# A change to a kernel

A Trainium2 kernel in Tile for eight cores. Each change is traced through the code before it is run; then its result is given, and at the end why.

## The inputs

From the reference program:

~~~python
kernel_name = 'mk_xattn_ffn_d1_seqx_r8_9eff33'
~~~

The reference program's inputs, by name, type and shape, before any split over the cores:

~~~text
x: bfloat16 [4, 256, 256]
ctx_512: bfloat16 [4, 256, 64]
L0_xattn_W0: bfloat16 [8, 64, 32]
L0_xattn_a_self0: bfloat16 [8, 32]
L0_xattn_a_neigh0: bfloat16 [8, 32]
L0_xattn_b0: bfloat16 [8, 32]
L0_xattn_W1: bfloat16 [8, 256, 32]
L0_xattn_a_self1: bfloat16 [8, 32]
L0_xattn_a_neigh1: bfloat16 [8, 32]
L0_xattn_b1: bfloat16 [8, 32]
L0_ffn_attn_norm_w: bfloat16 [256]
L0_ffn_q_w: bfloat16 [2048, 256]
L0_ffn_k_w: bfloat16 [512, 256]
L0_ffn_v_w: bfloat16 [512, 256]
L0_ffn_o_w: bfloat16 [256, 2048]
L0_ffn_q_norm_w: bfloat16 [128]
L0_ffn_k_norm_w: bfloat16 [128]
L0_ffn_ffn_norm_w: bfloat16 [256]
L0_ffn_gate_w: bfloat16 [8, 256]
L0_ffn_wg: bfloat16 [8, 176, 256]
L0_ffn_wu: bfloat16 [8, 176, 256]
L0_ffn_wd: bfloat16 [8, 256, 176]
~~~

## The kernel

This version passes the check below. Parts that the changes do not touch are left out, as marked.

~~~python
import numpy as np
import ml_dtypes
import concourse.bass as bass
from concourse import mybir, dve_ops
from concourse.replica_groups import get_dma_mask_from_physical, logical_to_physical_core_id
from concourse.libnrt import PhysicalAddress
F = mybir.dt.float32
BF = mybir.dt.bfloat16
H16 = mybir.dt.float16
AF = mybir.ActivationFunctionType
ALU = mybir.AluOpType
AX = mybir.AxisListType
def input_shard_spec():
    b = ("core_a", "core_b")
    return {
        "x": (b, "hbm", None),
        "ctx_512": (b, None, None),
        "L0_ffn_q_w": ("hbm", None),
        "L0_ffn_k_w": ("hbm", None),
        "L0_ffn_v_w": ("hbm", None),
        "L0_ffn_o_w": (None, "hbm"),
    }
def _tables():
    freqs = 1.0 / 1000000.0 ** (np.arange(0, 128, 2, dtype=np.float32) / 128)
    ang = np.outer(np.arange(256, dtype=np.float32), freqs).astype(np.float32)
    cos, sin = np.cos(ang), np.sin(ang)
    cT = np.concatenate([cos.T, cos.T], 0)
    sT = np.concatenate([sin.T, sin.T], 0)
    cr = np.concatenate([cos, cos], 1).reshape(2, 128, 128).transpose(1, 0, 2).reshape(128, 256)
    sr = np.concatenate([-sin, sin], 1).reshape(2, 128, 128).transpose(1, 0, 2).reshape(128, 256)
    ident = np.eye(128, dtype=np.float32)
    t = np.arange(128)
    mask = np.where(t[None, :] <= t[:, None], 0.0, -1e30).astype(np.float32)
    iota = np.tile(np.arange(8, dtype=np.float32), (128, 1))
    first = np.concatenate([ident, mask], 1).astype(ml_dtypes.bfloat16)
    return first, np.concatenate([cT, sT, cr, sr, iota], 1).astype(ml_dtypes.bfloat16)
PLAN = [
    ("K0", 0, 0), ("hv", 2, -1), ("K1", 0, 0), ("eps", 2, -1), ("rv", 3, -1), ("ksq0", 1, -1), ("Q0", 0, 2),
    ("kn1", 2, -1), ("Q1", 0, 2), ("kln", 1, -1), ("kn0", 2, -1), ("krope1", 3, -1), ("V", 0, 0), ("kra0", 2, -1),
    ("qcp0", 1, -1), ("ksq1", 1, -1), ("krb0", 2, -1), ("Q2", 0, 2), ("qma0", 2, -1), ("qcp1", 1, -1), ("kd0", 2, -1),
    ("qmb0", 2, -1), ("qcp2", 1, -1), ("krope0", 2, -1), ("qs0", 2, -1), ("ktr0", 0, 0), ("rk1", 3, -1),
    ("qma1", 2, -1), ("Q3", 0, 2), ("kev0", 1, -1), ("qmb1", 2, -1), ("qss0", 0, 2), ("qs1", 2, -1), ("qcp3", 1, -1),
    ("sc0", 0, 0), ("qma2", 2, -1), ("vx", 1, -1), ("kd1", 2, -1), ("sc1", 0, 0), ("qs3", 3, -1), ("mx0", 2, -1),
    ("qss1", 0, 1), ("qn0", 1, -1), ("sc2", 0, 0), ("mx1", 2, -1), ("qn1", 1, -1), ("sc3", 0, 0), ("nm0", 2, -1),
    ("qmb2", 2, -1), ("ex0", 1, -1), ("ktr1", 0, 1), ("mx2", 2, -1), ("nm1", 2, -1), ("mx3", 2, -1), ("kev1", 1, -1),
    ("tr0", 0, 2), ("ex1", 1, -1), ("nm3", 2, -1), ("qs2", 2, -1), ("sc4", 0, 0), ("nm2", 2, -1), ("qma3", 2, -1),
    ("qss2", 0, 1), ("qmb3", 2, -1), ("sc5", 0, 0), ("qn2", 1, -1), ("ae0", 2, -1), ("tr1", 0, 1), ("ex2", 1, -1),
    ("mx5", 2, -1), ("pv0", 0, 2), ("mx4", 2, -1), ("ex3", 1, -1), ("sc6", 0, 0), ("nm5", 2, -1), ("nm4", 2, -1),
    ("ae1", 2, -1), ("tr2", 0, 1), ("ex4", 1, -1), ("rc0", 2, -1), ("mx6", 2, -1), ("sc7", 0, 0), ("ae2", 2, -1),
    ("pv1", 0, 2), ("ex5", 1, -1), ("tr3", 0, 1), ("mx7", 2, -1), ("tr4", 0, 1), ("an0", 2, -1), ("nm7", 2, -1),
    ("ae3", 2, -1), ("pv2", 0, 2), ("nm6", 2, -1), ("ae4", 2, -1), ("tt0", 0, 1), ("ex6", 1, -1), ("rc2", 2, -1),
    ("rc1", 2, -1), ("tr5", 0, 1), ("an1", 2, -1), ("an2", 2, -1), ("ao0", 1, -1), ("pv3", 0, 2), ("ae5", 2, -1),
    ("ex7", 1, -1), ("pv4", 0, 0), ("tt1", 0, 1), ("rc3", 2, -1), ("po0", 0, 0), ("tr6", 0, 1), ("an3", 2, -1),
    ("po1", 0, 0), ("y", 3, -1), ("op0", 0, -1), ("ao1", 2, -1), ("pv5", 0, 2), ("rc4", 2, -1), ("ae6", 2, -1),
    ("tt2", 0, 0), ("tr7", 0, 1), ("op1", 0, -1), ("ao2", 2, -1), ("ae7", 1, -1), ("an4", 2, -1), ("pv6", 0, 2),
    ("tt3", 0, 1), ("rc5", 2, -1), ("op2", 0, -1), ("rc6", 2, -1), ("ao3", 1, -1), ("tt4", 0, 0), ("an6", 2, -1),
    ("ao4", 1, -1), ("an5", 2, -1), ("pde2", 0, 0), ("op3", 0, -1), ("pv7", 0, 2), ("tt5", 0, 1), ("op4", 0, -1),
    ("rc7", 2, -1), ("ao5", 1, -1), ("tt6", 0, 2), ("an7", 2, -1), ("ao6", 1, -1), ("pde1", 0, 0), ("vde1", 2, -1),
    ("vde2", 2, -1), ("tt7", 0, 1), ("op5", 0, -1), ("ao7", 1, -1), ("op6", 0, -1), ("op7", 0, -1),
]
PLAN_E3 = [("pde3", 0, 0), ("vde3", 2, -1)]
PLAN2 = [
    ("hid", 2, -1), ("ha0", 2, -1), ("ha1", 1, -1), ("sq", 2, -1), ("lm", 0, 1), ("pu0", 0, 0), ("mx", 2, -1),
    ("r3", 3, -1), ("pg0", 0, 0), ("ix", 2, -1), ("d2", 2, -1), ("uc0", 1, -1), ("if", 2, -1), ("pu1", 0, 0),
    ("ma", 2, -1), ("xh", 3, -1), ("t1", 1, -1), ("mb", 2, -1), ("pg1", 0, 0), ("th0", 1, -1), ("ms", 2, -1),
    ("md", 2, -1), ("pu2", 0, 0), ("cu", 2, -1), ("uc1", 1, -1), ("us0", 2, -1), ("pg2", 0, 0), ("th1", 1, -1),
    ("pr0", 2, -1), ("pu3", 0, 0), ("us1", 2, -1), ("uc2", 1, -1), ("dl", 2, -1), ("mt0", 0, 2), ("pr1", 2, -1),
    ("th2", 1, -1), ("pg3", 0, 0), ("us2", 2, -1), ("mt1", 0, 2), ("me0", 2, -1), ("t8", 1, -1),
    ("uc3", 1, -1), ("pr2", 2, -1), ("th3", 1, -1), ("ea", 2, -1), ("me1", 2, -1), ("dw0", 0, 1), ("us3", 2, -1),
    ("mt2", 0, 2), ("eb", 2, -1), ("pr3", 2, -1), ("dw1", 0, -1), ("ec", 2, -1), ("me2", 2, -1),
    ("mt3", 0, 2), ("dn", 2, -1), ("dw2", 0, -1), ("dn2", 2, -1), ("me3", 2, -1), ("rd", 2, -1), ("cb", 2, -1),
    ("dw3", 0, -1), ("fo", 2, -1),
]
def kernel(tc, ins, outs):
    nc = tc.nc
    ins = {k: v[tuple(slice(None) for _ in v.shape)] for k, v in ins.items()}
    out = outs[0][:, :, :]
    V, S, G, PE, SP = nc.vector, nc.scalar, nc.gpsimd, nc.tensor, nc.sync
    RG = [list(range(8))]
    t_first, t_rest = _tables()
    const_a = nc.inline_tensor(t_first, name="const_a")
    const_b = nc.inline_tensor(t_rest, name="const_b")
    X = {k.replace("L0_xattn_", "").replace("L0_ffn_", ""): v for k, v in ins.items()}
    with (
        tc.sbuf_pool(name="w", bufs=1) as wp,
        tc.sbuf_pool(name="t", bufs=2) as tp,
        tc.psum_pool(name="ps", bufs=1) as pp,
    ):
        cnt = [0]
        def W(shape, dt=BF, name=None):
            cnt[0] += 1
            return wp.tile(shape, dt, name=name or f"w{cnt[0]}", tag=f"w{cnt[0]}")
        def T(shape, dt, tag, bufs=2):
            return tp.tile(shape, dt, name=tag, tag=tag, bufs=bufs)
        def PZ(shape, dt=F):
            return pp.tile(shape, dt, name="z", tag="z", bufs=4)
        def PB(shape, dt=F):
            return pp.tile(shape, dt, name="b", tag="b", bufs=2)
        def PW(shape, dt=BF):
            return pp.tile(shape, dt, name="wt", tag="wt", bufs=2)
        def PBB(shape):
            return PB(shape, BF)
        def PZ_bf(shape):
            return PZ(shape, BF)
        def ecopy(E, o, i):
            (E.copy if E is S else E.tensor_copy)(o, i)
        S.preload_act_table_set("natural_log_exp_and_others")
        junk = W([128, 256])
        V.memset(junk[:], 0.0)
        ctx = W([128, 2, 128])
        V.memset(ctx[:, :, 64:128], 0.0)
        V.memset(ctx[:, :, 64:65], 1.0)
        W0 = W([128, 8, 32])
        V.memset(W0[64:128], 0.0)
        hsel = W([128, 2], F)
        for arm in tc.SwitchCoreId([mybir.EngineType.DVE]):
            V.memset(hsel[:, 0:1], 1.0 - arm.logical % 2)
            V.memset(hsel[:, 1:2], float(arm.logical % 2))
        SP.dma_start(out=ctx[:, :, 0:64], in_=ins["ctx_512"][0].rearrange("(c p) f -> p c f", p=128))
        ca = W([128, 256])
        S.dma_start(out=ca[:], in_=const_a[:, :])
        ident = ca[:, 0:128]
        maskd = ca[:, 128:256]
        SP.dma_start(out=W0[0:64], in_=X["W0"].rearrange("h f o -> f h o"))
        aas = W([128, 4, 256])
        def aload(eng, i, n, k):
            eng.dma_start(out=aas[0:k, i, :], in_=X[n].flatten().partition_broadcast(k))
        aload(S, 0, "a_self0", 64)
        aload(G, 1, "a_neigh0", 64)
        x_bf = W([128, 256])
        SP.dma_start(out=x_bf[:], in_=ins["x"][0])
        S.dma_start(out=W0[64:65].rearrange("p h o -> p (h o)"), in_=X["b0"].flatten().unsqueeze(0))
        W1 = W([128, 2, 8, 32])
        for c in range(2):
            (S, SP)[c].dma_start(
                out=W1[:, c], in_=X["W1"][:, c * 128 : (c + 1) * 128, :].rearrange("h f o -> f h o")
            )
        aload(G, 2, "a_self1", 128)
        aload(G, 3, "a_neigh1", 128)
        b1 = W([128, 256])
        nws = W([128, 5])
        wkb = W([128, 128])
        cb = W([128, 1032])
        SP.dma_start(out=cb[:], in_=const_b[:, :])
        cT = cb[:, 0:256]
        sT = cb[:, 256:512]
        cr = cb[:, 512:768].rearrange("p (r d) -> p r d", r=2)
        sr = cb[:, 768:1024].rearrange("p (r d) -> p r d", r=2)
        iota8 = cb[:, 1024:1032]
        kw = W([128, 4, 256])
        SP.dma_start(out=kw[:, 0:2], in_=X["k_w"].rearrange("(j p) d -> p j d", p=128))
        SP.dma_start(out=kw[:, 2:4], in_=X["v_w"].rearrange("(j p) d -> p j d", p=128))
        qw = W([128, 8, 256])
        SP.dma_start(out=qw[:], in_=X["q_w"].rearrange("(j p) d -> p j d", p=128))
        ow = W([128, 2, 1024])
        SP.dma_start(out=ow[:], in_=X["o_w"].rearrange("(c p) o -> p c o", p=128))
        SP.dma_start(out=b1[:], in_=X["b1"].flatten().partition_broadcast(128))
        with nc.allow_non_contiguous_dma(reason="small norm weight columns"):
            SP.dma_start(out=nws[:, 0:2], in_=X["attn_norm_w"].rearrange("(c p) -> p c", p=128))
            SP.dma_start(out=nws[:, 4:5], in_=X["q_norm_w"].rearrange("(c p) -> p c", p=128))
            SP.dma_start(out=nws[:, 2:4], in_=X["ffn_norm_w"].rearrange("(c p) -> p c", p=128))
        SP.dma_start(out=wkb[:], in_=X["k_norm_w"].partition_broadcast(128))
        gw = W([8, 256])
        SP.dma_start(out=gw[:], in_=X["gate_w"][:, :])
        wg = W([128, 11, 256])
        SP.dma_start(out=wg[:], in_=X["wg"].flatten_outer_dims().rearrange("(k p) d -> p k d", p=128))
        wu = W([128, 11, 256])
        SP.dma_start(out=wu[:], in_=X["wu"].flatten_outer_dims().rearrange("(k p) d -> p k d", p=128))
        wd = W([128, 2, 8, 176])
        mhalf = W([128, 4], F)
        V.memset(mhalf[:], -0.5)
        eps5 = W([128, 1], F)
        V.memset(eps5[:], 1e-5)
        onec = W([128, 1])
        V.memset(onec[:], 1.0)
        U0 = W([128, 2, 8])
        V.memset(U0[:], 0.0)
        fx = W([128, 2, 8, 33], H16)
        G.memset(fx[:, :, :, 32:33], 1.0)
        fx1 = W([128, 2, 8, 33], H16)
        G.memset(fx1[:, :, :, 32:33], 1.0)
        ev = W([128, 3, 256])
        ev2 = W([128, 4, 256])
        vx = W([128, 2, 2, 129])
        G.memset(vx[:, :, :, 128:129], 1.0)
        avg = W([128, 128])
        G.memset(avg[:], 1.0 / 128)
        U1 = W([128, 2, 2, 8])
        up = W([128, 2, 2, 8, 32], F)
        for i in range(2):
            G.tensor_tensor(
                up[:, i].rearrange("p c h o -> p c (h o)"), W1[:].rearrange("p c h o -> p c (h o)"),
                aas[:, 2 + i, :].unsqueeze(1).to_broadcast([128, 2, 256]), ALU.mult,
            )
        upv = up[:].rearrange("p i c h o -> p (i c h) o")
        for w_ in (16, 8, 4, 2):
            G.tensor_tensor(upv[:, :, 0:w_], upv[:, :, 0:w_], upv[:, :, w_ : 2 * w_], ALU.add)
        u1_done = G.tensor_tensor(
            U1[:].rearrange("p i c h -> p (i c h)"), upv[:, :, 0], upv[:, :, 1], ALU.add
        )
        with tc.issue_after(u1_done.ins):
            G.memset(ev[:], 0.0)
            G.memset(ev2[:], 0.0)
            xm1 = W([128, 256], F)
            G.tensor_scalar(xm1[:], x_bf[:], -1.0, None, ALU.add)
        def rsqrt_act(o, i, bias):
            ln = W([128, o.shape[1]], F)
            S.activation(ln[:], i, AF.Ln, bias=bias)
            S.activation(o, ln[:], AF.Exp, scale=-0.5)
        wkvT = W([128, 2, 512])
        wqT = W([128, 2, 1024])
        owT = W([128, 8, 256])
        wgT = W([128, 2, 1408])
        wuT = W([128, 2, 1408])
        wdT = W([128, 12, 256])
        gT = W([128, 2, 8])
        def tr_kv(c):
            pt = PW([128, 4, 128])
            for j in range(4):
                PE.transpose(pt[:, j, :], kw[:, j, c * 128 : (c + 1) * 128], ident)
            return lambda E: ecopy(E, wkvT[:, c, :], pt[:].rearrange("p j o -> p (j o)"))
        def tr_q(c):
            pt = PW([128, 8, 128])
            for j in range(8):
                PE.transpose(pt[:, j, :], qw[:, j, c * 128 : (c + 1) * 128], ident)
            return lambda E: ecopy(E, wqT[:, c, :], pt[:].rearrange("p j o -> p (j o)"))
        def tr_o(c):
            pt = PW([128, 8, 128])
            for j in range(8):
                PE.transpose(pt[:, j, :], ow[:, c, j * 128 : (j + 1) * 128], ident)
            return lambda E: ecopy(E, owT[:, :, c * 128 : (c + 1) * 128], pt[:])
        def tr_gu(n, PW=PW):
            src, dst = ((wg, wgT), (wu, wuT))[n // 4]
            c = n % 4 // 2
            lo, hi = ((0, 6), (6, 11))[n % 2]
            pt = PW([128, 8, 128])
            for k in range(lo, hi):
                PE.transpose(pt[:, k - lo, :], src[:, k, c * 128 : (c + 1) * 128], ident)
            return lambda E: ecopy(
                E, dst[:, c, lo * 128 : hi * 128], pt[:, 0 : hi - lo, :].rearrange("p k o -> p (k o)")
            )
        wdf = [wd[:, c].rearrange("p e i -> p (e i)") for c in range(2)]
        blocks = [(352 * i + o, w) for i in range(4) for o, w in ((0, 128), (128, 128), (256, 96))]
        def tr_d(i, PW=PW):
            pt = PW([128, 3, 2, 128])
            for k in range(3):
                lo, w = blocks[3 * i + k]
                for c in range(2):
                    PE.transpose(pt[0:w, k, c, :], wdf[c][:, lo : lo + w], ident)
            def ev(E):
                ecopy(E, wdT[:, 3 * i : 3 * i + 2, :], pt[:, 0:2].rearrange("p k c o -> p k (c o)"))
                ecopy(E, wdT[0:96, 3 * i + 2, :], pt[0:96, 2].rearrange("p c o -> p (c o)"))
            return ev
        def tr_g(PW=PW):
            pt = PW([128, 2, 8])
            for c in range(2):
                PE.transpose(pt[:, c, :], gw[:, c * 128 : (c + 1) * 128], ident[0:8, 0:8])
            return lambda E: ecopy(E, gT[:], pt[:])
        def peer(arm, rank):
            ph = logical_to_physical_core_id(arm.logical - arm.logical % 8 + rank, arm.node_id_4)
            pa = PhysicalAddress.from_phys(ph, node_id=arm.node_id_4)
            return pa, get_dma_mask_from_physical(arm.pa.phys, ph)
        def peer_mask(arm, src, dst):
            base_ = arm.logical - arm.logical % 8
            ph = [logical_to_physical_core_id(base_ + r, arm.node_id_4) for r in (src, dst)]
            return get_dma_mask_from_physical(*ph)
        def exchange(full, own):
            with tc.collective(replica_groups=RG, shared_outs=[full[:]], sems=1, alternate_barrier_sems=True) as cc:
                (recv,) = cc.sems
                for arm in tc.SwitchCoreId([mybir.EngineType.Pool]):
                    rank = arm.logical % 8
                    me, m0 = peer(arm, rank)
                    pa, m1 = peer(arm, rank ^ 1)
                    cc.remote_dma_fused(
                        [
                            bass.RemoteDMATransfer(
                                dma_engine_mask=m0 & m1,
                                srcs=[own],
                                dsts=[
                                    bass.Dst(full[:, rank % 2], rid=q.rid, pnc=q.pnc, write_sem=recv.sem)
                                    for q in (pa, me)
                                ],
                            )
                        ]
                    )
                cc.wait_inc(recv, 32, acquire=[full[:]])
        ENG = {mybir.EngineType.PE, mybir.EngineType.Activation, mybir.EngineType.DVE}
        with tc.manual_schedule(engines=ENG):
            def warm(n, k=256):
                if n:
                    ps = PW([128, 256], F)
                    for i in range(n):
                        PE.matmul(ps[:, 0:k], junk[:, 0:128], junk[:, 0:k], start=True, stop=True)
            warm(8)
            ident16 = W([128, 128], H16)
            S.copy(ident16[:], ident)
            cxT = W([128, 2, 128], H16)
            cxo = W([128, 128], H16)
            pt = PB([128, 2, 128], BF)
            for c in range(2):
                PE.transpose(pt[:, c, :], ctx[:, c, :], ident)
            V.tensor_copy(cxT[:], pt[:])
            V.tensor_scalar(cxo[:], cxT[:, 0, :], hsel[:, 0:1], None, ALU.mult)
            V.scalar_tensor_tensor(cxo[:], cxT[:, 1, :], hsel[:, 1:2], cxo[:], ALU.mult, ALU.add)
            warm(10)
            pr = W([128, 2, 256])
            with nc.allow_low_precision("bf16 projection vector"):
                for i in (1, 0):
                    V.tensor_tensor(pr[0:64, i], W0[0:64].rearrange("p h o -> p (h o)"), aas[0:64, i], ALU.mult)
                V.tensor_reduce(
                    U0[0:64].rearrange("p i h -> p (i h)"), pr[0:64].rearrange("p i (h o) -> p (i h) o", h=8), AX.X, ALU.add
                )
            st = W([128, 6], F)
            mv = W([128, 2], F)
            V.bn_stats(st[:], x_bf[:])
            V.bn_aggr(mv[:], st[:])
            rstd = W([128, 1], F)
            Bm = W([128, 256], F)
            class Gat:
                def __init__(g_, U, n, own, every, f, fin):
                    g_.U, g_.n, g_.own, g_.every, g_.f, g_.fin = U, n, own, every, f, fin
                    g_.z, g_.L, g_.nm, g_.p, g_.pt, g_.pT, g_.pv, g_.r, g_.e = ({} for _ in range(9))
                    g_.zs = {}
                def s(g_, g, cs):
                    if g not in g_.z:
                        g_.z[g] = PZ([128, 2, 256])
                    for c in cs:
                        PE.matmul(
                            g_.z[g][:], g_.own[c],
                            g_.U(0, c)[:, 2 * g : 2 * g + 2].unsqueeze(2).to_broadcast([128, 2, 256]),
                            start=(c == 0), stop=False, skip_group_check=True,
                        )
                def w(g_, g):
                    for k in range(2):
                        h = 2 * g + k
                        for c in range(g_.n):
                            PE.matmul(
                                g_.z[g][:, k, :], g_.U(1, c)[:, h : h + 1].to_broadcast([128, 128]), g_.every[c],
                                start=False, stop=False, skip_group_check=True,
                            )
                def relu(g_, g):
                    g_.L[g] = T([128, 2, 256], BF, "gL", 4)
                    S.activation(g_.L[g][:], g_.z[g][:], AF.Relu, scale=4.0)
                def acc(g_, g):
                    PE.matmul(g_.z[g][:], ident, g_.L[g][:], start=False, stop=True, skip_group_check=True)
                def mask(g_, g):
                    z = g_.z[g]
                    g_.zs[g] = [T([128, 256], F, f"gz{k}", 4) for k in range(2)]
                    g_.nm[g] = [T([128, 1], F, f"gnm{k}", 4) for k in range(2)]
                    for k in range(2):
                        V.custom_op(
                            dve_ops.TENSOR_TENSOR_REDUCE_ADD_MIN,
                            out=g_.zs[g][k][:], in0=z[:, k], in1=Bm[:], s0=3.0e38, s1=-0.2, accum_out=g_.nm[g][k][:],
                        )
                def exp(g_, g):
                    g_.p[g] = T([128, 2, 256], H16, "gp", 4)
                    for k in range(2):
                        S.activation(g_.p[g][:, k], g_.zs[g][k][:], AF.Exp, bias=g_.nm[g][k][:], scale=-1.0)
                def tr(g_, g):
                    g_.pt[g] = PB([128, 4, 128], H16)
                    for k in range(2):
                        for c in range(2):
                            PE.transpose(
                                g_.pt[g][:, 2 * k + c, :], g_.p[g][:, k, c * 128 : (c + 1) * 128], ident16[:]
                            )
                def ev(g_, g, E=V):
                    g_.pT[g] = T([128, 4, 128], H16, "gpT", 4)
                    ecopy(E, g_.pT[g][:], g_.pt[g][:])
                def pvm(g_, q):
                    g_.pv[q] = PZ([128, 4, 33])
                    for k in range(4):
                        for c in range(2):
                            PE.matmul(
                                g_.pv[q][:, k, :], g_.pT[2 * q + k // 2][:, 2 * (k % 2) + c, :],
                                g_.f[:, c, 4 * q + k, :], start=(c == 0), stop=(c == 1),
                            )
                def norm(g_, q):
                    pv = g_.pv[q]
                    g_.r[q] = T([128, 128], F, "gr")
                    ri = T([128, 4], F, "gri")
                    V.reciprocal(ri[:], pv[:, :, 32])
                    V.tensor_tensor(
                        g_.r[q][:].rearrange("p (h o) -> p h o", h=4), pv[:, :, 0:32],
                        ri[:].unsqueeze(2).to_broadcast([128, 4, 32]), ALU.mult,
                    )
                def fexp(g_, q):
                    g_.e[q] = T([128, 128], F, "ge")
                    S.activation(g_.e[q][:], g_.r[q][:], AF.Exp)
            hTo = W([128, 2, 128], H16)
            hT2 = W([128, 2, 256], H16)
            hT = hT2[:].rearrange("p r (c n) -> p r c n", c=2)
            rm0, h0t = {}, {}
            a = Gat(
                lambda i, c: U0[:, i, :], 1, [cxo[:]], [cxT[:].rearrange("p c n -> p (c n)")], fx, None
            )
            b_ = Gat(
                lambda i, c: U1[:, i, c, :], 2, [hTo[:, c, :] for c in range(2)],
                [hT[:, :, c, :] for c in range(2)], fx1, None,
            )
            def elu0(q):
                rm0[q] = T([128, 128], F, "grm")
                V.tensor_scalar(rm0[q][:], a.r[q][:], 0.0, -1.0, ALU.max, ALU.add)
            def h0(q):
                h0t[q] = T([128, 128], H16, "h0")
                V.scalar_tensor_tensor(h0t[q][:], a.e[q][:], 1.0, rm0[q][:], ALU.min, ALU.add)
            def h0T(q, E):
                pt = PB([128, 128], H16)
                PE.transpose(pt[:], h0t[q][:], ident16[:])
                ecopy(E, hTo[:, q, :], pt[:])
            pf = PB([128, 2, 256])
            for r in range(2):
                PE.matmul(
                    pf[:, r, :], cxT[:, r, :], W0[:].rearrange("p h o -> p (h o)"), start=True, stop=True,
                    skip_group_check=True,
                )
            S.copy(fx[:, :, :, 0:32], pf[:].rearrange("p r (h o) -> p r h o", h=8))
            rsqrt_act(rstd[:], mv[:, 1:2], eps5[:])
            a.s(0, [0]), a.w(0), a.relu(0), a.s(1, [0]), a.w(1), a.relu(1)
            a.s(2, [0]), a.w(2), a.relu(2), a.acc(0), a.s(3, [0]), a.w(3), a.relu(3), a.acc(1)
            V.tensor_scalar(Bm[:], x_bf[:], mv[:, 0:1], rstd[:], ALU.subtract, ALU.mult)
            V.tensor_scalar(Bm[:], Bm[:], 5e10, -5e10, ALU.mult, ALU.add)
            a.mask(0), a.acc(2), a.acc(3), a.mask(1), a.exp(0), warm(3)
            a.tr(0), a.mask(2), a.exp(1), a.ev(0), warm(2), a.tr(1), a.mask(3)
            a.exp(2), a.ev(1)
            kv0 = tr_kv(0)
            a.tr(2), a.exp(3), a.ev(2), a.pvm(0), a.norm(0), kv0(S)
            kv1 = tr_kv(1)
            a.tr(3), a.fexp(0), a.ev(3), elu0(0), a.pvm(1)
            kv1(S)
            q0 = tr_q(0)
            gu1 = tr_gu(1, PZ_bf)
            a.norm(1), h0(0), a.fexp(1), gu1(S), elu0(1), h0(1), h0T(0, V)
            q1 = tr_q(1)
            h0T(1, V)
            V.memset(wd[:, 0, 0, 0:1], 0.0)
            for c in range(2):
                SP.dma_start(out=wd[:, c], in_=X["wd"][:, c * 128 : (c + 1) * 128, :].rearrange("e p i -> p e i"))
            for g in range(4):
                b_.s(g, [0])
            for g in range(4):
                b_.s(g, [1])
            gu0 = tr_gu(0)
            exchange(hT2, hTo[:].rearrange("p c n -> p (c n)"))
        with tc.manual_schedule(engines=ENG | {mybir.EngineType.Pool}):
            q0(S), q1(V)
            nwsf = W([128, 5], F)
            V.tensor_copy(nwsf[:], nws[:])
            CA = W([128, 2, 128])
            SB = W([128, 2, 128])
            for r_ in range(2):
                V.tensor_tensor(CA[:, r_, :], cr[:, r_, :], wkb[:], ALU.mult)
                V.tensor_tensor(SB[:, r_, 0:64], sr[:, r_, 0:64], wkb[:, 64:128], ALU.mult)
                V.tensor_tensor(SB[:, r_, 64:128], sr[:, r_, 64:128], wkb[:, 0:64], ALU.mult)
            TC = W([128, 256])
            TS = W([128, 256])
            V.tensor_scalar(TC[:], cT, nwsf[:, 4:5], None, ALU.mult)
            V.tensor_scalar(TS[:], sT, nwsf[:, 4:5], None, ALU.mult)
            gu0(V)
            dgh = W([128, 2, 128], H16)
            for r_ in range(2):
                V.tensor_scalar(dgh[:, r_], ident16[:], hsel[:, r_ : r_ + 1], None, ALU.mult)
            x1 = W([128, 256], F)
            st2 = W([128, 2, 6], F)
            def elu1(q):
                rm0[q] = T([128, 128], F, "grm")
                V.scalar_tensor_tensor(
                    rm0[q][:], b_.r[q][:], 0.0, xm1[:, 128 * q : 128 * q + 128], ALU.max, ALU.add
                )
            def h1(q):
                sl = slice(128 * q, 128 * q + 128)
                V.scalar_tensor_tensor(x1[:, sl], b_.e[q][:], 1.0, rm0[q][:], ALU.min, ALU.add)
            b_.w(0), b_.relu(0), b_.w(1), b_.relu(1)
            b_.w(2), b_.acc(0), b_.relu(2)
            b_.w(3), b_.acc(1), b_.relu(3), b_.mask(0), b_.mask(1), b_.acc(2)
            pf = PW([128, 2, 256], F)
            for r in range(2):
                for c in range(2):
                    PE.matmul(
                        pf[:, r, :], hT[:, r, c, :], W1[:, c].rearrange("p h o -> p (h o)"), start=(c == 0), stop=False,
                        skip_group_check=True,
                    )
                PE.matmul(pf[:, r, :], avg[:], b1[:], start=False, stop=True, skip_group_check=True)
            b_.acc(3), b_.exp(0), b_.mask(2), b_.mask(3)
            b_.tr(0), b_.exp(1), b_.ev(0)
            V.tensor_copy(fx1[:, :, :, 0:32], pf[:].rearrange("p r (h o) -> p r h o", h=8))
            o0 = tr_o(0)
            b_.tr(1), b_.exp(2), b_.ev(1)
            gu5 = tr_gu(5, PZ_bf)
            b_.tr(2), b_.exp(3), b_.ev(2), b_.pvm(0), o0(S), b_.norm(0)
            gu2 = tr_gu(2)
            b_.tr(3), b_.fexp(0), b_.ev(3), elu1(0)
            b_.pvm(1), gu2(S), h1(0)
            o1 = tr_o(1)
            ri = T([128, 4], F, "gri")
            V.reciprocal(ri[:], b_.pv[1][:, :, 32])
            V.bn_stats(st2[:, 0], x1[:, 0:128])
            b_.r[1] = T([128, 128], F, "gr")
            V.tensor_tensor(
                b_.r[1][:].rearrange("p (h o) -> p h o", h=4), b_.pv[1][:, :, 0:32],
                ri[:].unsqueeze(2).to_broadcast([128, 4, 32]), ALU.mult,
            )
            b_.fexp(1), gu5(S), elu1(1)
            h1(1)
            o1(S)
            gu3 = tr_gu(3, PZ_bf)
            wb = PB([128, 256])
            for i in range(4):
                PE.matmul(wb[:], junk[:, 0:128], junk[:], start=True, stop=True)
            V.bn_stats(st2[:, 1], x1[:, 128:256])
            mv2 = W([128, 2], F)
            V.bn_aggr(mv2[:], st2[:])
            hc = W([128, 256])
            for c in range(2):
                V.tensor_scalar(
                    hc[:, c * 128 : c * 128 + 128], x1[:, c * 128 : c * 128 + 128], mv2[:, 0:1], None, ALU.subtract
                )
            msg = W([128, 258])
            v2 = W([128, 1], F)
            V.tensor_scalar(v2[:], mv2[:, 1:2], 1.0 + 1e-6, 1e-11, ALU.mult, ALU.add)
            pt = [PB([128, 128], BF) for c in range(2)]
            for c in range(2):
                PE.transpose(pt[c][:], hc[:, c * 128 : (c + 1) * 128], ident)
            V.tensor_copy(msg[:, 256:257], v2[:])
            V.tensor_scalar(msg[:, 0:128], pt[0][:], nwsf[:, 0:1], None, ALU.mult)
            V.tensor_tensor(msg[:, 257:258], v2[:], msg[:, 256:257], ALU.subtract)
            S.activation(msg[:, 128:256], pt[1][:], AF.Copy, scale=nwsf[:, 1:2])
            ry = W([128, 1], F)
            gu3(S)
            rsqrt_act(ry[:], mv2[:, 1:2], eps5[:])
            hm = W([128, 2, 258])
            exchange(hm, msg[:])
            hnT = hm[:, :, 0:256].rearrange("p r (c n) -> p r c n", c=2)
            gu4 = tr_gu(4)
            gu4(V)
            gu6 = tr_gu(6)
            gu7 = tr_gu(7, PZ_bf)
            gu6(V), gu7(V)
            tg = tr_g(PBB)
            de0 = tr_d(0, PZ_bf)
            tg(V), de0(S)
            ksq = W([128, 2, 2], F)
            kln = W([128, 2], F)
            rk = [W([128, 2], F) for g in range(2)]
            ke = W([128, 2], F)
            kn = [W([128, 2, 128]) for g in range(2)]
            kro = W([128, 2, 2, 2, 128])
            km = W([128, 2, 2, 128])
            kT = W([128, 2, 2, 256])
            dg = W([128, 2, 2, 128])
            hv = W([128, 2], F)
            rv = W([128, 2], F)
            epk = W([128, 2], F)
            epq = W([128, 2], F)
            qb = W([128, 8, 256])
            m1 = W([128, 8, 256])
            m2 = W([128, 8, 256])
            qsq = W([128, 8, 256])
            qln = W([128, 2, 8], F)
            rq = W([128, 2, 8], F)
            AT = W([128, 8, 256])
            y = W([128, 256], H16)
            ps = {}
            def engine(e):
                return {0: PE, 1: S, 2: V, 3: G}[e]
            def alloc(t, shape, dt=F):
                return (PZ, PB, PW)[t](shape, dt)
            def op_hv(n, E, t):
                V.tensor_tensor(hv[:], hm[:, :, 256], hm[:, :, 257], ALU.add)
            def op_eps(n, E, t):
                V.tensor_scalar(epk[:], hv[:], 1e-6, None, ALU.mult)
                V.tensor_scalar(epq[:], hv[:], 128e-6, None, ALU.mult)
            def op_rv(n, E, t):
                G.tensor_tensor(rv[:], hv[:], mhalf[:, 0:2], ALU.pow)
            def op_K(g, E, t):
                ps["K", g] = alloc(t, [128, 2, 128])
                for r_ in range(2):
                    for c in range(2):
                        PE.matmul(
                            ps["K", g][:, r_], hnT[:, r_, c, :], wkvT[:, c, 128 * g : 128 * g + 128], start=(c == 0),
                            stop=(c == 1), skip_group_check=True,
                        )
            def op_V(n, E, t):
                ps["V"] = alloc(t, [128, 2, 256])
                for r_ in range(2):
                    for c in range(2):
                        PE.matmul(
                            ps["V"][:, r_], hnT[:, r_, c, :], wkvT[:, c, 256:512], start=(c == 0), stop=(c == 1),
                            skip_group_check=True,
                        )
            def op_vx(n, E, t):
                for r_ in range(2):
                    S.activation(
                        vx[:, r_, :, 0:128], ps["V"][:, r_].rearrange("p (g d) -> p g d", g=2), AF.Copy,
                        scale=rv[:, r_ : r_ + 1],
                    )
            def op_ksq(g, E, t):
                for r_ in range(2):
                    sq = T([128, 128], BF, "ksq")
                    S.activation(sq[:], ps["K", g][:, r_], AF.Square, accum_out=ksq[:, g, r_ : r_ + 1])
            def op_kln(n, E, t):
                for r_ in range(2):
                    S.activation(
                        kln[:, r_ : r_ + 1], ksq[:, 0, r_ : r_ + 1], AF.Ln, bias=epk[:, r_ : r_ + 1], scale=1.0 / 128
                    )
                S.activation(rk[0][:], kln[:], AF.Exp, scale=-0.5)
            def op_rk(n, E, t):
                G.tensor_scalar(ke[:], ksq[:, 1], 1.0 / 128, None, ALU.mult)
                G.tensor_tensor(ke[:], ke[:], epk[:], ALU.add)
                G.tensor_tensor(rk[1][:], ke[:], mhalf[:, 0:2], ALU.pow)
            def ksrc(g):
                return kn[g][:]
            def op_kra(g, E, t):
                E.tensor_tensor(kro[:, 0, :, g], ksrc(g), CA[:], ALU.mult)
                E.tensor_tensor(km[:, :, g, 0:64], ksrc(g)[:, :, 64:128], SB[:, :, 0:64], ALU.mult)
                E.tensor_tensor(km[:, :, g, 64:128], ksrc(g)[:, :, 0:64], SB[:, :, 64:128], ALU.mult)
            def op_krb(g, E, t):
                E.tensor_tensor(kro[:, 0, :, g], kro[:, 0, :, g], km[:, :, g], ALU.add)
            def op_krope(g, E, t):
                if g:
                    op_kra(g, E, t), op_krb(g, E, t)
                E.tensor_copy(kro[:, 1, :, g, 0:64], kro[:, 0, :, g, 64:128])
                E.tensor_scalar(kro[:, 1, :, g, 64:128], kro[:, 0, :, g, 0:64], -1.0, None, ALU.mult)
            def op_kd(g, E, t):
                for r_ in range(2):
                    E.tensor_scalar(dg[:, g, r_], ident, rk[g][:, r_ : r_ + 1], None, ALU.mult)
            def op_kn(g, E, t):
                ecopy(E, kn[g][:], ps["K", g][:])
            def op_ktr(g, E, t):
                pt = ps["ktr", g] = alloc(t, [128, 2, 256])
                for v_ in range(2):
                    for r_ in range(2):
                        PE.matmul(
                            pt[:, v_, r_ * 128 : r_ * 128 + 128], kro[:, v_, r_, g, :], dg[:, g, r_], start=True, stop=True,
                            skip_group_check=True,
                        )
            def op_kev(g, E, t):
                ecopy(E, kT[:, :, g, :], ps["ktr", g][:])
            def op_Q(j2, E, t):
                pq = ps["Q", j2] = alloc(t, [128, 2, 256])
                for jj in range(2):
                    j = 2 * j2 + jj
                    for c in range(2):
                        PE.matmul(
                            pq[:, jj, :], wqT[:, c, j * 128 : (j + 1) * 128], hnT[:, :, c, :],
                            start=(c == 0), stop=(c == 1),
                        )
            def op_qcp(j2, E, t):
                S.copy(qb[:, 2 * j2 : 2 * j2 + 2], ps["Q", j2][:])
            def op_qma(j2, E, t, m=m1, tab=TC):
                js = slice(2 * j2, 2 * j2 + 2)
                E.tensor_tensor(m[:, js], qb[:, js], tab[:].unsqueeze(1).to_broadcast([128, 2, 256]), ALU.mult)
            def op_qmb(j2, E, t):
                op_qma(j2, E, t, m2, TS)
            def op_qs(j2, E, t):
                js = slice(2 * j2, 2 * j2 + 2)
                if E is S:
                    S.activation(qsq[:, js], qb[:, js], AF.Square)
                else:
                    E.tensor_tensor(qsq[:, js], qb[:, js], qb[:, js], ALU.mult)
            def heads(n):
                return range(2 * n, 2 * n + 2) if n < 2 else range(4, 8)
            def op_qss(n, E, t):
                pt = ps["qss", n] = alloc(t, [128, 2, len(heads(n))])
                for i, j in enumerate(heads(n)):
                    for r_ in range(2):
                        PE.matmul(
                            pt[:, r_, i : i + 1], qsq[:, j, r_ * 128 : (r_ + 1) * 128], onec[:], start=True, stop=True,
                            skip_group_check=True,
                        )
            def op_qn(n, E, t):
                js = slice(heads(n)[0], heads(n)[-1] + 1)
                for r_ in range(2):
                    S.activation(qln[:, r_, js], ps["qss", n][:, r_], AF.Ln, bias=epq[:, r_ : r_ + 1])
                S.activation(rq[:, :, js], qln[:, :, js], AF.Exp, scale=-0.5)
            def op_sc(j, E, t):
                g = j // 4
                sc = ps["sc", j] = alloc(t, [128, 384])
                for v_, m in enumerate((m1, m2)):
                    PE.matmul(sc[:, 0:128], m[:, j, 0:128], kT[:, v_, g, 0:128], start=(v_ == 0), stop=False)
                PE.matmul(sc[:, 0:128], ident, maskd, start=False, stop=True)
                for v_, m in enumerate((m1, m2)):
                    PE.matmul(
                        sc[:, 128:384], m[:, j, 128:256], kT[:, v_, g, :], start=(v_ == 0), stop=False,
                        skip_group_check=True,
                    )
                PE.matmul(sc[:, 256:384], ident, maskd, start=False, stop=True, skip_group_check=True)
            def op_mx(j, E, t):
                mx = ps["mx", j] = T([128, 2], F, "amx", 8)
                V.tensor_reduce(mx[:, 0:1], ps["sc", j][:, 0:128], AX.X, ALU.max)
                V.tensor_reduce(mx[:, 1:2], ps["sc", j][:, 128:384], AX.X, ALU.max)
            def op_nm(j, E, t):
                nb = ps["nb", j] = T([128, 2], F, "anb", 8)
                V.scalar_tensor_tensor(nb[:], ps["mx", j][:], -1.0, rq[:, :, j], ALU.mult, ALU.mult)
            def op_ex(j, E, t):
                p = ps["p", j] = T([128, 384], BF, "ap", 4)
                for r_, (lo, hi) in enumerate(((0, 128), (128, 384))):
                    S.activation(
                        p[:, lo:hi], ps["sc", j][:, lo:hi], AF.Exp, bias=ps["nb", j][:, r_ : r_ + 1],
                        scale=rq[:, r_, j : j + 1],
                    )
            def op_tr(j, E, t):
                pt = ps["tr", j] = alloc(t, [128, 3, 128], BF)
                for a_ in range(3):
                    PE.transpose(pt[:, a_, :], ps["p", j][:, a_ * 128 : (a_ + 1) * 128], ident)
            def op_ae(j, E, t):
                ps["pT", j] = T([128, 3, 128], BF, "apT", 4)
                ecopy(E, ps["pT", j][:], ps["tr", j][:])
            def op_pv(j, E, t):
                g = j // 4
                pT = ps["pT", j]
                pv = ps["pv", j] = alloc(t, [128, 2, 129])
                for r_, a_, sb, st_, sp_ in ((0, 0, 0, True, True), (1, 1, 0, True, False), (1, 2, 1, False, True)):
                    PE.matmul(
                        pv[:, r_, :], pT[:, a_, :], vx[:, sb, g, :], start=st_, stop=sp_, skip_group_check=True
                    )
            def op_rc(j, E, t):
                ps["zi", j] = T([128, 2], F, "azi", 8)
                V.reciprocal(ps["zi", j][:], ps["pv", j][:, :, 128])
            def op_an(j, E, t):
                ps["on", j] = T([128, 2, 128], BF, "aon", 4)
                V.tensor_tensor(
                    ps["on", j][:], ps["pv", j][:, :, 0:128], ps["zi", j][:].unsqueeze(2).to_broadcast([128, 2, 128]),
                    ALU.mult,
                )
            def op_tt(j, E, t):
                pt = ps["tt", j] = alloc(t, [128, 2, 128], BF)
                for r_ in range(2):
                    PE.transpose(pt[:, r_, :], ps["on", j][:, r_, :], ident)
            def op_ao(j, E, t):
                ecopy(E, AT[:, j], ps["tt", j][:].rearrange("p r q -> p (r q)"))
            def op_po(r_, E, t):
                ps["po", r_] = alloc(t, [128, 256])
            def op_op(j, E, t):
                for r_ in range(2):
                    PE.matmul(
                        ps["po", r_][:], AT[:, j, r_ * 128 : (r_ + 1) * 128], owT[:, j, :], start=(j == 0), stop=(j == 7),
                    )
            def op_y(n, E, t):
                G.tensor_scalar(y[:], x1[:], mv2[:, 0:1], ry[:], ALU.subtract, ALU.mult)
            def op_pgu(n, E, t):
                ps["gu", n] = tr_gu(n, lambda sh: alloc(t, sh, BF))
            def op_vgu(n, E, t):
                ps["gu", n](E)
            def op_pde(n, E, t):
                ps["de", n] = tr_d(n, lambda sh: alloc(t, sh, BF))
            def op_vde(n, E, t):
                ps["de", n](E)
            def op_ptg(n, E, t):
                ps["tg"] = tr_g(lambda sh: alloc(t, sh, BF))
            def op_vtg(n, E, t):
                ps["tg"](E)
            def run(plan, prefix, table):
                for name, e, t in plan:
                    key, n = (name[:-1], int(name[-1])) if name[-1].isdigit() else (name, 0)
                    table[prefix + key](n, engine(e), t)
# ... lines 756 to 806 left out
            def x_hid(n, E, t):
                V.tensor_tensor(hid[:], hp[:], orecv[:], ALU.add)
            def x_pde(n, E, t):
                ps["de", n] = tr_d(n, lambda sh: alloc(t, sh, BF))
            def x_vde(n, E, t):
                ps["de", n](E)
            def x_sq(n, E, t):
                V.tensor_tensor_reduce(hsq[:], hid[:], hid[:], 1.0 / 256, 1e-6, ALU.mult, ALU.add, vs[:])
            def x_ha(c, E, t):
                if E is S:
                    S.activation(h2T[:, c, :], ht[c][:], AF.Copy, scale=nwsf[:, 2 + c : 3 + c])
                else:
                    V.tensor_scalar(h2T[:, c, :], ht[c][:], nwsf[:, 2 + c : 3 + c], None, ALU.mult)
            def x_r(n, E, t):
                G.tensor_tensor(r3[:], vs[:], mhalf[:, 0:1], ALU.pow)
            def x_xh(n, E, t):
                G.tensor_tensor(xh[:], x1[:], hid[:], ALU.add)
            def x_lm(n, E, t):
                ps["lm"] = alloc(t, [128, 8])
                for c in range(2):
                    PE.matmul(ps["lm"][:], h2T[:, c, :], gT[:, c, :], start=(c == 0), stop=(c == 1))
            def x_mx(n, E, t):
                V.max(mx8[:], ps["lm"][:])
            def x_d(n, E, t):
                V.tensor_scalar(d2[:], mx8[:, 0:1], mx8[:, 1:2], 0.5, ALU.subtract, ALU.mult)
            def x_dl(n, E, t):
                V.tensor_scalar(dl[:], ps["lm"][:], mx8[:, 0:1], 0.5, ALU.subtract, ALU.mult)
            def x_t(n, E, t):
                o, i = (t1, d2) if n == 1 else (tn, dl)
                S.activation(o[:], i[:], AF.Tanh, scale=r3[:])
            def x_ix(n, E, t):
                V.max_index(ix8[:], mx8[:], ps["lm"][:])
            def x_if(n, E, t):
                V.tensor_copy(ixf[:], ix8[:, 0:2])
            def x_ma(n, E, t):
                V.tensor_scalar(mkA[:], iota8, ixf[:, 0:1], None, ALU.is_equal)
            def x_mb(n, E, t):
                V.tensor_scalar(mkB[:], iota8, ixf[:, 1:2], None, ALU.is_equal)
            def x_ms(n, E, t):
                V.tensor_tensor(mks[:], mkA[:], mkB[:], ALU.add)
            def x_md(n, E, t):
                V.tensor_tensor(mkd[:], mkA[:], mkB[:], ALU.subtract)
            def x_cu(n, E, t):
                V.scalar_tensor_tensor(cu[:], mkd[:], t1[:], mks[:], ALU.mult, ALU.add)
            def x_ea(n, E, t):
                V.tensor_scalar(omt[:], tn[:], -1.0, 1.0, ALU.mult, ALU.add)
            def x_eb(n, E, t):
                V.reciprocal(omt[:], omt[:])
            def x_ec(n, E, t):
                V.scalar_tensor_tensor(ex[:], tn[:], 1.0, omt[:], ALU.add, ALU.mult, accum_out=Zr[:])
            def x_dn(n, E, t):
                if n == 2:
                    V.tensor_scalar(den[:], den[:], 1e-9, 2.0, ALU.mult, ALU.add)
                else:
                    V.tensor_scalar(den[:], t1[:], 1.0, Zr[:], ALU.add, ALU.mult)
            def x_rd(n, E, t):
                V.reciprocal(rden[:], den[:])
            def x_cb(n, E, t):
                V.tensor_tensor(rr[:], rden[:], r3[:], ALU.mult)
            def x_pg(i, E, t, key="pg", wT=wgT):
                pt = ps[key, i] = alloc(t, [128, 352])
                for c in range(2):
                    PE.matmul(pt[:], h2T[:, c, :], wT[:, c, sl[i]], start=(c == 0), stop=(c == 1))
            def x_pu(i, E, t):
                x_pg(i, E, t, "pu", wuT)
            def x_th(i, E, t):
                S.activation(gm[:, sl[i]], ps["pg", i][:], AF.Silu, scale=r3[:])
            def x_uc(i, E, t):
                ecopy(E, ur[:, sl[i]], ps["pu", i][:])
                ps["ur", i] = True
            def experts(i):
                for e_ in (2 * i, 2 * i + 1):
                    yield e_ - 2 * i, slice(176 * e_, 176 * e_ + 176), cu[:, e_ : e_ + 1]
            def x_up(i, E, t):
                for k, es, w in experts(i):
                    S.activation(uc[:, es], ps["pu", i][:, 176 * k : 176 * k + 176], AF.Copy, scale=w)
                ps["ur", i] = True
            def x_us(i, E, t):
                for k, es, w in experts(i):
                    V.tensor_scalar(uc[:, es], ur[:, es], w, None, ALU.mult)
            def x_pr(i, E, t):
                if ("ur", i) in ps:
                    V.tensor_tensor(act[:, sl[i]], gm[:, sl[i]], uc[:, sl[i]], ALU.mult)
                else:
                    for k, es, w in experts(i):
                        V.scalar_tensor_tensor(
                            act[:, es], ps["pu", i][:, 176 * k : 176 * k + 176], w, gm[:, es], ALU.mult, ALU.mult
                        )
            def x_mt(i, E, t):
                pt = ps["mt", i] = alloc(t, [128, 3, 128], BF)
                for k in range(3):
                    lo, w = blocks[3 * i + k]
                    PE.transpose(pt[0:w, k, :], act[:, lo : lo + w], ident)
            def x_me(i, E, t):
                ps["aT", i] = T([128, 3, 128], BF, "aT", 4)
                ecopy(E, ps["aT", i][:, 0:2], ps["mt", i][:, 0:2])
                ecopy(E, ps["aT", i][0:96, 2], ps["mt", i][0:96, 2])
            def x_dw(i, E, t):
                if i == 0:
                    ps["pd"] = alloc(t, [128, 256])
                for k in range(3):
                    w = blocks[3 * i + k][1]
                    PE.matmul(
                        ps["pd"][:], ps["aT", i][0:w, k, :], wdT[0:w, 3 * i + k, :], start=(i == 0 and k == 0),
                        stop=(i == 3 and k == 2),
                    )
            def x_fo(n, E, t):
                V.scalar_tensor_tensor(fo[:], ps["pd"][:], rr[:], xh[:], ALU.mult, ALU.add)
# ... lines 915 to 942 left out
~~~

## The check

Each version is built for the chip and then run in the instruction-level simulator with its race detector on. The run must end, and the outputs must be finite and agree with the reference within bounds. A version can fail by a data race, a semaphore race, a deadlock, NaN or inf, wrong values, a read of memory that it has not written, or a refusal by the build. The simulator fills memory that was never written with NaN and refuses most reads of bytes that still belong to an earlier tile. Tile gives a tile its slot at its first write; tiles of one tag take their slots in the order in which the code first writes them, while other ready work may be reordered; a deadlock over slots is found when the kernel is built.

## Change 1, to the kernel above

~~~diff
--- before.py
+++ after.py
@@ -46,17 +46,18 @@
     ("tr0", 0, 2), ("ex1", 1, -1), ("nm3", 2, -1), ("qs2", 2, -1), ("sc4", 0, 0), ("nm2", 2, -1), ("qma3", 2, -1),
     ("qss2", 0, 1), ("qmb3", 2, -1), ("sc5", 0, 0), ("qn2", 1, -1), ("ae0", 2, -1), ("tr1", 0, 1), ("ex2", 1, -1),
     ("mx5", 2, -1), ("pv0", 0, 2), ("mx4", 2, -1), ("ex3", 1, -1), ("sc6", 0, 0), ("nm5", 2, -1), ("nm4", 2, -1),
-    ("ae1", 2, -1), ("tr2", 0, 1), ("ex4", 1, -1), ("rc0", 2, -1), ("mx6", 2, -1), ("sc7", 0, 0), ("ae2", 2, -1),
-    ("pv1", 0, 2), ("ex5", 1, -1), ("tr3", 0, 1), ("mx7", 2, -1), ("tr4", 0, 1), ("an0", 2, -1), ("nm7", 2, -1),
-    ("ae3", 2, -1), ("pv2", 0, 2), ("nm6", 2, -1), ("ae4", 2, -1), ("tt0", 0, 1), ("ex6", 1, -1), ("rc2", 2, -1),
-    ("rc1", 2, -1), ("tr5", 0, 1), ("an1", 2, -1), ("an2", 2, -1), ("ao0", 1, -1), ("pv3", 0, 2), ("ae5", 2, -1),
-    ("ex7", 1, -1), ("pv4", 0, 0), ("tt1", 0, 1), ("rc3", 2, -1), ("po0", 0, 0), ("tr6", 0, 1), ("an3", 2, -1),
-    ("po1", 0, 0), ("y", 3, -1), ("op0", 0, -1), ("ao1", 2, -1), ("pv5", 0, 2), ("rc4", 2, -1), ("ae6", 2, -1),
-    ("tt2", 0, 0), ("tr7", 0, 1), ("op1", 0, -1), ("ao2", 2, -1), ("ae7", 1, -1), ("an4", 2, -1), ("pv6", 0, 2),
-    ("tt3", 0, 1), ("rc5", 2, -1), ("op2", 0, -1), ("rc6", 2, -1), ("ao3", 1, -1), ("tt4", 0, 0), ("an6", 2, -1),
-    ("ao4", 1, -1), ("an5", 2, -1), ("pde2", 0, 0), ("op3", 0, -1), ("pv7", 0, 2), ("tt5", 0, 1), ("op4", 0, -1),
-    ("rc7", 2, -1), ("ao5", 1, -1), ("tt6", 0, 2), ("an7", 2, -1), ("ao6", 1, -1), ("pde1", 0, 0), ("vde1", 2, -1),
-    ("vde2", 2, -1), ("tt7", 0, 1), ("op5", 0, -1), ("ao7", 1, -1), ("op6", 0, -1), ("op7", 0, -1),
+    ("ae1", 2, -1), ("tr2", 0, 1), ("ex4", 1, -1), ("rc0", 2, -1), ("mx6", 2, -1), ("sc7", 0, 0), ("pde0", 0, 0),
+    ("vde0", 1, -1), ("ae2", 2, -1), ("pv1", 0, 2), ("ex5", 1, -1), ("tr3", 0, 1), ("mx7", 2, -1), ("tr4", 0, 1),
+    ("an0", 2, -1), ("nm7", 2, -1), ("ae3", 2, -1), ("pv2", 0, 2), ("nm6", 2, -1), ("ae4", 2, -1), ("tt0", 0, 1),
+    ("ex6", 1, -1), ("rc2", 2, -1), ("rc1", 2, -1), ("tr5", 0, 1), ("an1", 2, -1), ("an2", 2, -1), ("ao0", 1, -1),
+    ("pv3", 0, 2), ("ae5", 2, -1), ("ex7", 1, -1), ("pv4", 0, 0), ("tt1", 0, 1), ("rc3", 2, -1), ("po0", 0, 0),
+    ("tr6", 0, 1), ("an3", 2, -1), ("po1", 0, 0), ("y", 3, -1), ("op0", 0, -1), ("ao1", 2, -1), ("pv5", 0, 2),
+    ("rc4", 2, -1), ("ae6", 2, -1), ("tt2", 0, 0), ("tr7", 0, 1), ("op1", 0, -1), ("ao2", 2, -1), ("ae7", 1, -1),
+    ("an4", 2, -1), ("pv6", 0, 2), ("tt3", 0, 1), ("rc5", 2, -1), ("op2", 0, -1), ("rc6", 2, -1), ("ao3", 1, -1),
+    ("tt4", 0, 0), ("an6", 2, -1), ("ao4", 1, -1), ("an5", 2, -1), ("pde2", 0, 0), ("op3", 0, -1), ("pv7", 0, 2),
+    ("tt5", 0, 1), ("op4", 0, -1), ("rc7", 2, -1), ("ao5", 1, -1), ("tt6", 0, 2), ("an7", 2, -1), ("ao6", 1, -1),
+    ("pde1", 0, 0), ("vde1", 2, -1), ("vde2", 2, -1), ("tt7", 0, 1), ("op5", 0, -1), ("ao7", 1, -1), ("op6", 0, -1),
+    ("op7", 0, -1),
 ]
 PLAN_E3 = [("pde3", 0, 0), ("vde3", 2, -1)]
 PLAN2 = [
@@ -433,6 +434,7 @@
             q1 = tr_q(1)
             h0T(1, V)
             V.memset(wd[:, 0, 0, 0:1], 0.0)
+            q0(S), q1(V)
             for c in range(2):
                 SP.dma_start(out=wd[:, c], in_=X["wd"][:, c * 128 : (c + 1) * 128, :].rearrange("e p i -> p e i"))
             for g in range(4):
@@ -442,7 +444,6 @@
             gu0 = tr_gu(0)
             exchange(hT2, hTo[:].rearrange("p c n -> p (c n)"))
         with tc.manual_schedule(engines=ENG | {mybir.EngineType.Pool}):
-            q0(S), q1(V)
             nwsf = W([128, 5], F)
             V.tensor_copy(nwsf[:], nws[:])
             CA = W([128, 2, 128])
@@ -536,8 +537,7 @@
             gu7 = tr_gu(7, PZ_bf)
             gu6(V), gu7(V)
             tg = tr_g(PBB)
-            de0 = tr_d(0, PZ_bf)
-            tg(V), de0(S)
+            tg(V)
             ksq = W([128, 2, 2], F)
             kln = W([128, 2], F)
             rk = [W([128, 2], F) for g in range(2)]
~~~

### Trace

1. The hunks in order.
 - Hunk 1, `PLAN`: `("pde0", 0, 0)` and `("vde0", 1, -1)` are inserted after `("sc7", 0, 0)`; the other entries are reflowed. Touches PSUM tag "z" (4 bufs), `wd`, `wdT[:, 0:3]`, TensorE and ScalarE order.
 - Hunk 2: `q0(S), q1(V)` now stands after `V.memset(wd[:, 0, 0, 0:1], 0.0)` and before the `wd` loads. Touches the two "wt" tiles of `tr_q` and `wqT`.
 - Hunk 3: the same two calls leave the head of the second schedule block.
 - Hunk 4: `de0 = tr_d(0, PZ_bf)` and `de0(S)` leave; `tg(V)` stays.

2. Is the reflow otherwise the same list? Old tail after sc7: ae2, pv1, ex5, tr3, mx7, tr4, an0, nm7, ae3, pv2, nm6, ae4, tt0, ex6, rc2, rc1, tr5, an1, an2, ao0, pv3, ae5, ex7, pv4, tt1, rc3, po0, tr6, an3, po1, y, op0 and on. The new tail reads identically after vde0, with the same engine and pool digits, down to op7. Only the pair is new.

3. Do the names resolve? `run` splits "pde0" into key "pde" and n = 0. The table lookup already serves "pde1" and "pde2" of the same `PLAN`, so `op_pde` and `op_vde` are reachable. `op_pde` stores `tr_d(0, lambda sh: alloc(t, sh, BF))`; t = 0 picks PZ, giving [128,3,2,128] bf16. That is 1536 bytes per partition, inside one 2 KiB bank, the same tile that `PZ_bf` gave. `engine(1)` is S, so `ps["de", 0](S)` issues the two `S.copy` calls that `de0(S)` issued. ScalarE may read PSUM and write SBUF bf16. Legal.

4. Bytes of pde0. `blocks[0..2]` are (0,128), (128,128), (256,96). The transposes write `pt[0:128,0]`, `pt[0:128,1]` and `pt[0:96,2]`, for both c. The evacuation reads `pt[:, 0:2]` and `pt[0:96, 2]`: exactly those. `wdT[0:96, 2, :]` is all of slice 2 that `x_dw` reads, through `wT[0:w]` with w = 96. The source `wd` is loaded by the two DMAs of the first block, before this point in the code, so the read-after-write is tracked. Unit-step bf16 transposes with rows of 128 elements are whole aligned words, the form in which the Trainium skill's PSUM page says each element lands at its own address. Closed.

5. Does the evacuation still precede its reader? `wdT[:, 0:3]` is read by dw0 in `PLAN2`, with vde0 in `PLAN`. Lines 756 to 806 are left out, so the exact calls are not visible; vde1 and vde2 come later in the same `PLAN` and are needed by the same dw chain. Slice 0 is ready before them in program order.

6. Slots of tag "z", 4 bufs. Question: can pde0 wait for a slot whose release stands behind it? First writes in `PLAN` order: K0, K1, V, ktr0, sc0 to sc7, pde0, pv4, then po0/po1 (first written at op0), tt2, tt4, pde2, pde1. Just after sc7 the four slots hold sc4, sc5, sc6, sc7. pde0 takes the slot of sc4, whose readers are mx4 and ex4. Both stand before sc7 in the list. ex4 on ScalarE precedes vde0.
 - ex4 needs nm4, rq (from qn2) and a slot of tag "ap", 4 bufs: that of p0, read by tr0. All earlier on their engines.
 - TensorE before pde0: tr2 (needs ex2), sc7 (needs the slot of sc3, released by mx3 and ex3). None waits for vde0 or anything later.
 So pde0 waits on ex4, vde0 waits on pde0, and ex5 follows. No cycle.

7. Later z tiles now come after pde0.
 - pv4 needs at the latest sc5's slot: mx5 and ex5. ex5 is the ScalarE entry after vde0 and stands before pv4. It needs nm5, already done on VectorE, and p1's "ap" slot, read by tr1.
 - po0 needs at the latest sc6's slot: ex6. It stands before tr5 and needs nm6, which on VectorE follows ae2, mx7, an0, nm7, ae3. Those need tr2, sc7, pv0, rc0 and tr3: TensorE work before po0's first write.
 - po1 needs at the latest sc7's slot: ex7, behind ao0 on ScalarE. ao0 needs tt0, issued on TensorE before tr5. ex7 needs p3's "ap" slot, read by tr3. It stands ahead of op0.
 Op0 itself needs ao0, so TensorE at op0 was already behind ScalarE's ao0; ex7 is the very next ScalarE entry and needs nothing from TensorE after op0. Closed.

8. Middle and last z trips. With po0 and po1 held until the projection is consumed, two slots rotate. tt2 takes the slot that pv4, po0 and po1 leave: pde0's tile is released by vde0, far earlier, and ex5, ex6 and ex7 stand before tt2. tt4 takes the slot of pv4 or tt2: pv4 is released by rc4 and an4, tt2 by ao2. tt4 already needs an4, and ao2 precedes an4 on VectorE. pde2 takes the other of these two slots; both releases stand before. pde1 then needs tt4's ao4 or vde2. Here: is vde2 before pde1? No: the VectorE list has vde1 and then vde2 after pde1. The slot left for pde1 must therefore be tt4's, released by ao4 on ScalarE, listed before pde2. With two rotating slots after pv4 and tt2 are gone, tt4 and pde2 occupy them, and pde1 gets tt4's once ao4 ends. That does not need vde2, so no cycle. The count of rotating slots is the same as before.

9. Accumulation state on reused banks. A z bank that held pde0's transposes next holds a later z tile: tt2's transposes overwrite all [128,2,128]. po0 and po1 begin with `start=(j == 0)`, each in its own bank, as two live tiles. pv4 begins each r_ with start=True. Nothing depends on the bank's previous contents.

10. Removing de0 at the head. z demand there drops by one between gu7 and K0; K0 needs only older releases. ScalarE goes from gu3 and the `rsqrt_act` calls to ksq0. `tg(V)` still writes `gT` from the "b" tile. No other use of the Python name `de0` is printed; left-out lines cannot be checked, yet the values are kept in `ps`.

11. Moving `q0(S), q1(V)`. "wt" order: kv0, kv1, q0, q1, gu0. q0 takes kv0's slot, released by `kv0(S)`; q1 takes kv1's, released by `kv1(S)`. gu0's first write needs q0's slot, released by `q0(S)`, which now stands before `gu0 = tr_gu(0)` instead of after. On ScalarE, `q0(S)` follows `gu1(S)` and `fexp(1)`; its producer q0 sits on TensorE before gu1. On VectorE `q1(V)` follows the copy of `h0T(1, V)`, and TensorE issues q1's transposes before h0T(1)'s, so its data do not lie behind any VectorE work still to come.

12. Could the new VectorE or ScalarE wait stall the exchange or the weights? The `wd` DMA depends on the memset, which precedes `q1(V)` on VectorE. The exchange sends `hTo`, written by the two h0T copies earlier. b_.s(0..3) needs z slots released by `norm(1)` and `gu1(S)`, both earlier. The qw load depends on neither `wd` nor the exchange. `wqT` gets two disjoint halves by c, read first by op_Q after both; Tile tracks them. In the second block VectorE starts with `nwsf`, unaffected. Closed.

13. Engine overlap in PSUM: vde0 on ScalarE reads pde0's bank while VectorE may read sc7. The Trainium skill's PSUM page makes two engines on one bank and quadrant an error, but each z tile is padded to its own bank, so these are different banks; reuse of the pde0 bank waits for vde0's release.

14. Weighing. The riskiest new access is pde0's first write into a fully occupied z pool; ex4, listed ahead of sc7 and ahead of vde0 on ScalarE, closes it, and ex6 and ex7 close po0 and po1 at the latest. No fault follows from the printed lines, so the forecast is that the version passes.

Verdict before the run: it passes the check (chance of passing: 93 in 100).

### Result

The version passed the check.

## Why change 1 passed

A near version deadlocked:

~~~text
concourse.bass_interp.DeadlockException: Deadlock detected!
Tile z_3137 (needed by I-3138, InstMatmult from kernel.py::728) is waiting for a slot of tag 'z' (without tag= or offset=, a tile's tag is its name) of pool 'ps' (bufs=4); all of that tag's slots are held by z_3039, z_3108, z_3117, z_3124.
If the tiles on a line above must be live at the same time, raise bufs= for their tag or give some of them another tag.
Core 0, ins I-3139, InstMatmult from kernel.py::728 deadlocked waiting for instruction I-3138, InstMatmult from kernel.py::728 to start in instruction I-3139
[cut]
~~~

From that version to this one:

~~~diff
--- before.py
+++ after.py
@@ -48,10 +48,10 @@
     ("mx5", 2, -1), ("pv0", 0, 2), ("mx4", 2, -1), ("ex3", 1, -1), ("sc6", 0, 0), ("nm5", 2, -1), ("nm4", 2, -1),
     ("ae1", 2, -1), ("tr2", 0, 1), ("ex4", 1, -1), ("rc0", 2, -1), ("mx6", 2, -1), ("sc7", 0, 0), ("pde0", 0, 0),
-    ("ae2", 2, -1), ("pv1", 0, 2), ("ex5", 1, -1), ("tr3", 0, 1), ("mx7", 2, -1), ("tr4", 0, 1), ("an0", 2, -1),
-    ("nm7", 2, -1), ("ae3", 2, -1), ("pv2", 0, 2), ("nm6", 2, -1), ("ae4", 2, -1), ("tt0", 0, 1), ("ex6", 1, -1),
-    ("rc2", 2, -1), ("rc1", 2, -1), ("tr5", 0, 1), ("an1", 2, -1), ("an2", 2, -1), ("ao0", 1, -1), ("pv3", 0, 2),
-    ("ae5", 2, -1), ("ex7", 1, -1), ("pv4", 0, 0), ("tt1", 0, 1), ("rc3", 2, -1), ("po0", 0, 0), ("tr6", 0, 1),
-    ("an3", 2, -1), ("po1", 0, 0), ("y", 3, -1), ("op0", 0, -1), ("ao1", 2, -1), ("pv5", 0, 2), ("rc4", 2, -1),
-    ("ae6", 2, -1), ("tt2", 0, 0), ("tr7", 0, 1), ("op1", 0, -1), ("ao2", 2, -1), ("ae7", 1, -1), ("vde0", 1, -1),
+    ("vde0", 1, -1), ("ae2", 2, -1), ("pv1", 0, 2), ("ex5", 1, -1), ("tr3", 0, 1), ("mx7", 2, -1), ("tr4", 0, 1),
+    ("an0", 2, -1), ("nm7", 2, -1), ("ae3", 2, -1), ("pv2", 0, 2), ("nm6", 2, -1), ("ae4", 2, -1), ("tt0", 0, 1),
+    ("ex6", 1, -1), ("rc2", 2, -1), ("rc1", 2, -1), ("tr5", 0, 1), ("an1", 2, -1), ("an2", 2, -1), ("ao0", 1, -1),
+    ("pv3", 0, 2), ("ae5", 2, -1), ("ex7", 1, -1), ("pv4", 0, 0), ("tt1", 0, 1), ("rc3", 2, -1), ("po0", 0, 0),
+    ("tr6", 0, 1), ("an3", 2, -1), ("po1", 0, 0), ("y", 3, -1), ("op0", 0, -1), ("ao1", 2, -1), ("pv5", 0, 2),
+    ("rc4", 2, -1), ("ae6", 2, -1), ("tt2", 0, 0), ("tr7", 0, 1), ("op1", 0, -1), ("ao2", 2, -1), ("ae7", 1, -1),
     ("an4", 2, -1), ("pv6", 0, 2), ("tt3", 0, 1), ("rc5", 2, -1), ("op2", 0, -1), ("rc6", 2, -1), ("ao3", 1, -1),
     ("tt4", 0, 0), ("an6", 2, -1), ("ao4", 1, -1), ("an5", 2, -1), ("pde2", 0, 0), ("op3", 0, -1), ("pv7", 0, 2),
~~~

The tightest place is the release of `pde0`'s tile. Tag "z" has `bufs=4`. After `sc7` the first writes run `pde0`, `pv4`, `po0`, `po1` (both at `op0`), then `tt2`. `po0` and `po1` stay live through the projection, and `pv4` until `an4`, so `tt2` finds no free slot as long as `pde0` is held too, which `("vde0", 1, -1)` ends. Here that entry stands directly after `pde0`, before `ex5`; it needs only `pde0`'s transposes, so `tt2` never waits on later work.

In the near version `("vde0", 1, -1)` stood after `("ae7", 1, -1)`. The ring is then: `tt2` waits for `vde0`; `vde0` is behind `ae7` on ScalarE; `ae7` copies `tr7`'s tile; `tr7` is behind `tt2` on TensorE. The message fits: a tag 'z' tile needed by a matmul, I-3138, finds all four slots held, and I-3139 waits behind it. They are the two transposes of `op_tt` for `tt2`, and the holders are `pde0`, `pv4`, `po0` and `po1`: counting tiles and instructions in one series through the near plan from `pde0` at 3039 puts `pv4`, `po0`, `po1` and `tt2` at exactly 3108, 3117, 3124 and 3137.

The rule comes from the message and the plan: when a first write finds all four slots held, at least one holder's releasing instruction must not depend on work queued behind that write.

On a chip. No chip run of this version is shown, and a pass in the simulator leaves that open.

The trace in hindsight. The forecast was right. Step 8 decides it: with `pv4`, `po0` and `po1` held, `tt2` needs `pde0`'s tile released, and `vde0` stands far earlier. Recounting gives the same later rotation: `tt4` and `pde2` on the slots of `pv4` and `tt2`, `pde1` on `tt4`'s after `ao4`.

Step 7 is false in a detail: "tr2, sc7, pv0, rc0 and tr3: TensorE work". `("rc0", 2, -1)` is VectorE work; it reads `pv0`, so its conclusion holds. Step 4 misquotes `x_dw`: the operand there is `wdT[0:w, 3 * i + k, :]`, not `wT[0:w]`; its byte count is unaffected.

Step 14 names `pde0`'s first write as riskiest; the near run shows that its release, ahead of `tt2`, was.

Steps 5 and 10 rest partly on left-out lines; the pass settles those doubts in the simulator. It also settles the earlier `q0(S), q1(V)` of step 11 there.

To carry over. When a plan edit adds a tile to a full tag, name the later tile that reuses its slot and check that the releasing instruction, and everything ahead of it on its engine, needs nothing queued behind that later tile's first write.
